# A change to a kernel

A Trainium2 kernel in Tile for eight cores. Each change is traced through the code before it is run; then its result is given, and at the end why.

## The inputs

From the reference program:

~~~python
kernel_name = 'mk_conv_seq_d2_conv_nchw256_cc1be4'
~~~

The reference program's inputs, by name, type and shape, before any split over the cores:

~~~text
x: bfloat16 [32, 256, 32, 32]
L0_conv_Wg: bfloat16 [128, 256]
L0_conv_bg: bfloat16 [128]
L0_conv_Wth: bfloat16 [128, 256]
L0_conv_bth: bfloat16 [128]
L0_conv_Wph: bfloat16 [128, 256]
L0_conv_bph: bfloat16 [128]
L0_conv_Ww: bfloat16 [256, 128]
L0_conv_bw: bfloat16 [256]
L0_conv_gamma: bfloat16 [256]
L0_conv_beta: bfloat16 [256]
L1_conv_weights: bfloat16 [256, 256, 3, 3]
L1_conv_gamma: bfloat16 [256]
L1_conv_beta: bfloat16 [256]
~~~

## The kernel

This version passes the check below.

~~~python
import ml_dtypes
import numpy as np
from concourse import mybir
from concourse.libnrt import (
    PhysicalAddress,
    get_dma_mask_from_physical,
    logical_to_physical_core_id,
)
BF16 = mybir.dt.bfloat16
F16 = mybir.dt.float16
F32 = mybir.dt.float32
AF = mybir.ActivationFunctionType
ALU = mybir.AluOpType
ET = mybir.EngineType
AX = mybir.AxisListType
GROUPS = [list(range(8))]
J = 4
HW = 1024
PW = 34
EPS = 1e-5
O_X = 0
O_U = 16384
O_YP = 28672
O_REC = 36864
O_P = 36864
O_TH = 69632
O_PH = 73728
O_G = 77824
O_YN = 81984
O_SGN = 90112
O_HS = 99328
O_UP = 108544
O_RAW = 117760
O_A = 127232
O_YC = 136576
O_V = 153664
def input_shard_spec():
    return {"x": (("core_a", "core_b", "hbm"), None, None, None)}
def kernel(tc, ins, outs):
    nc = tc.nc
    out = outs[0]
    x_in = ins["x"]
    eye = np.eye(128, dtype=np.float32)
    sel4_np = np.tile(np.eye(4, dtype=np.float32) / 8.0, (8, 1))
    sel2_np = np.tile(np.eye(2, dtype=np.float32) / 8.0, (8, 1))
    ident_d = nc.inline_tensor(eye, name="c_ident")
    identb_d = nc.inline_tensor(eye.astype(ml_dtypes.bfloat16), name="c_identb")
    sel4_d = nc.inline_tensor(sel4_np, name="c_sel4")
    sel2_d = nc.inline_tensor(sel2_np, name="c_sel2")
    with (
        tc.sbuf_pool(name="misc", bufs=1) as misc,
        tc.sbuf_pool(name="main", bufs=1) as main,
    ):
        xt = [main.tile([128, 2, HW], BF16, name=f"x{j}", offset=O_X + j * 4096) for j in range(J)]
        wsm = misc.tile([128, 3, 256], BF16, name="wsm")
        ww = misc.tile([128, 2, 128], BF16, name="ww")
        ident = misc.tile([128, 128], F32, name="ident")
        identb = misc.tile([128, 128], BF16, name="identb")
        identh = misc.tile([128, 128], F16, name="identh")
        sel4 = misc.tile([32, 4], F32, name="sel4")
        sel2 = misc.tile([16, 2], F32, name="sel2")
        vecb = misc.tile([128, 12], BF16, name="vecb")
        vec = misc.tile([128, 12], F32, name="vec")
        raw = [main.tile([128, 2304], BF16, name=f"raw{h}", offset=O_RAW + h * 4608) for h in range(2)]
        def xview(j):
            return x_in[j].rearrange("(k p) h w -> p k (h w)", p=128)
        nc.scalar.dma_start(out=identb[:], in_=identb_d[:, :])
        for i, n in enumerate(("L0_conv_Wth", "L0_conv_Wph", "L0_conv_Wg")):
            nc.scalar.dma_start(out=wsm[:, i, :], in_=ins[n][:, :])
        for k in range(2):
            nc.sync.dma_start(out=xt[0][:, k, :], in_=xview(0)[:, k, :])
        with nc.allow_non_contiguous_dma("small vectors"):
            for c, n in ((0, "L0_conv_bth"), (1, "L0_conv_bph"), (2, "L0_conv_bg")):
                nc.gpsimd.dma_start(out=vecb[:, c : c + 1], in_=ins[n].rearrange("(p o) -> p o", o=1))
        nc.gpsimd.dma_start(out=ident[:], in_=ident_d[:, :])
        nc.scalar.dma_start(out=ww[:], in_=ins["L0_conv_Ww"].rearrange("(k p) c -> p k c", p=128))
        nc.sync.dma_start(out=xt[1][:], in_=xview(1))
        wv = ins["L1_conv_weights"].rearrange("(k p) i a b -> k p (i a b)", p=128)
        for h in range(2):
            nc.sync.dma_start(out=raw[h][:], in_=wv[h])
        nc.sync.dma_start(out=xt[2][:], in_=xview(2))
        nc.sync.dma_start(out=xt[3][:], in_=xview(3))
        with nc.allow_non_contiguous_dma("small vectors"):
            for c, n in (
                (4, "L0_conv_gamma"),
                (6, "L0_conv_beta"),
                (8, "L1_conv_gamma"),
                (10, "L1_conv_beta"),
            ):
                nc.sync.dma_start(out=vecb[:, c : c + 2], in_=ins[n].rearrange("(k p) -> p k", p=128))
            nc.sync.dma_start(out=sel4[:], in_=sel4_d[:, :])
            nc.sync.dma_start(out=sel2[:], in_=sel2_d[:, :])
        nc.vector.tensor_copy(vec[:, 0:3], vecb[:, 0:3])
        nc.vector.tensor_copy(identh[:], identb[:])
        mhalf = misc.tile([128, 2], F32, name="mhalf")
        nc.gpsimd.memset(mhalf[:], -0.5)
        st1 = misc.tile([128, 2, 8, 6], F32, name="st1")
        mv1 = misc.tile([128, 2, 2], F32, name="mv1")
        ms1 = misc.tile([128, 2, 2], F32, name="ms1")
        snd1 = misc.tile([4, 128], F32, name="snd1")
        rcv1 = misc.tile([32, 128], F32, name="rcv1")
        gl1 = misc.tile([128, 4], F32, name="gl1")
        s1 = misc.tile([128, 2], F32, name="s1")
        t1 = misc.tile([128, 2], F32, name="t1")
        tmp1 = misc.tile([128, 4], F32, name="tmp1")
        asum = misc.tile([128, 2], F32, name="asum")
        alpha = misc.tile([128, 2], F32, name="alpha")
        wT = misc.tile([128, 6, 128], BF16, name="wT")
        wwT = misc.tile([128, 2, 128], BF16, name="wwT")
        yc = [main.tile([128, HW], F16, name=f"yc{j}", offset=O_YC + j * 2048) for j in range(J)]
        U = main.tile([128, 2, 12, 256], BF16, name="U", offset=O_U)
        sgn = [main.tile([128, 9, 256], BF16, name=f"sgn{h}", offset=O_SGN + h * 4608) for h in range(2)]
        hs = [main.tile([128, 9, 256], BF16, name=f"hs{h}", offset=O_HS + h * 4608) for h in range(2)]
        up = [main.tile([128, 2, 3, 256], BF16, name=f"up{h}", offset=O_UP + h * 3072) for h in range(2)]
        e02 = main.tile([128, 2, 3, 256], BF16, name="e02", offset=O_UP + 6144)
        def prep_weights(h):
            nc.scalar.activation(
                sgn[h][:].rearrange("p t i -> p i t"), raw[h][:].rearrange("p (i t) -> p i t", t=9), AF.Sign
            )
            nc.vector.tensor_reduce(asum[:, h : h + 1], raw[h][:], AX.X, ALU.add, apply_absolute_value=True)
            nc.vector.tensor_scalar_mul(alpha[:, h : h + 1], asum[:, h : h + 1], 1.0 / 2304.0)
            nc.gpsimd.tensor_scalar_mul(hs[h][:], sgn[h][:], 0.5)
            nc.gpsimd.tensor_tensor(e02[:, h], hs[h][:, 0:3], hs[h][:, 6:9], ALU.add)
            nc.gpsimd.tensor_tensor(up[h][:, 0], e02[:, h], hs[h][:, 3:6], ALU.add)
            nc.gpsimd.tensor_tensor(up[h][:, 1], e02[:, h], hs[h][:, 3:6], ALU.subtract)
        def utrans(ps_tile, h, k, grp, eng):
            pt = ps_tile(BF16, 1024)
            for e in range(6):
                kk, kx = grp * 2 + e // 3, e % 3
                isl = slice(k * 128, (k + 1) * 128)
                if kk == 0:
                    src = sgn[h][:, kx, isl]
                elif kk == 3:
                    src = sgn[h][:, 6 + kx, isl]
                else:
                    src = up[h][:, kk - 1, kx, isl]
                nc.tensor.transpose(pt[:, e * 128 : (e + 1) * 128], src, identb[:])
            dst = U[:, k, grp * 6 : grp * 6 + 6, h * 128 : (h + 1) * 128]
            srcp = pt[:, :768].rearrange("p (e o) -> p e o", o=128)
            if eng == "v":
                nc.vector.tensor_copy(dst, srcp)
            else:
                nc.scalar.copy(dst, srcp)
        with tc.psum_pool(name="psA", bufs=1) as psA:
            def mm(dtype=F32, n=512):
                return psA.tile([128, n], dtype, name="mm", tag="mm", bufs=4)
            pw = mm(BF16, 1024)
            for i in range(3):
                for k in range(2):
                    q = i * 2 + k
                    nc.tensor.transpose(pw[:, q * 128 : (q + 1) * 128], wsm[:, i, k * 128 : (k + 1) * 128], identb[:])
            nc.vector.tensor_copy(wT[:].rearrange("p a b -> p (a b)"), pw[:, :768])
            th, ph, gT, P, yn = {}, {}, {}, {}, {}
            def qkv(j):
                b = j % 2
                th[j] = main.tile([128, HW], F16, name=f"th{j}", offset=O_TH + b * 2048)
                ph[j] = main.tile([128, HW], F16, name=f"ph{j}", offset=O_PH + b * 2048)
                gT[j] = main.tile([128, 8, 129], F16, name=f"g{j}", offset=O_G + b * 2080)
                for n in range(2):
                    for dst, wi, bi in ((ph[j], 1, 1), (th[j], 0, 0)):
                        ps = mm()
                        for k in range(2):
                            nc.tensor.matmul(
                                ps[:], wT[:, wi * 2 + k, :], xt[j][:, k, n * 512 : (n + 1) * 512],
                                start=(k == 0), stop=(k == 1),
                            )
                        dsl = dst[:, n * 512 : (n + 1) * 512]
                        if wi == 0 or j == 0:
                            nc.scalar.activation(dsl, ps[:], AF.Identity, bias=vec[:, bi : bi + 1])
                        else:
                            nc.vector.tensor_scalar_add(dsl, ps[:], vec[:, bi : bi + 1])
                nc.gpsimd.memset(gT[j][:, :, 128:129], 1.0)
                for q in range(2):
                    ps = mm()
                    for t in range(4):
                        m = q * 4 + t
                        for k in range(2):
                            nc.tensor.matmul(
                                ps[:, t * 128 : (t + 1) * 128], xt[j][:, k, m * 128 : (m + 1) * 128], wT[:, 4 + k, :],
                                start=(k == 0), stop=(k == 1),
                            )
                    nc.vector.tensor_copy(
                        gT[j][:, q * 4 : q * 4 + 4, :128], ps[:].rearrange("p (t c) -> p t c", c=128)
                    )
            def ftile(j, m):
                if m == 0:
                    P[j] = main.tile([128, 8, HW], F16, name=f"P{j}", offset=O_P + (j % 2) * 16384)
                ps = psA.tile([128, HW], F32, name="f", tag="f", bufs=2)
                for n in range(2):
                    nc.tensor.matmul(
                        ps[:, n * 512 : (n + 1) * 512], ph[j][:, m * 128 : (m + 1) * 128],
                        th[j][:, n * 512 : (n + 1) * 512], start=True, stop=True,
                    )
                nc.scalar.activation(P[j][:, m, :], ps[:], AF.Exp)
            ypsum = {}
            def ytile(j, t):
                if t == 0:
                    yn[j] = main.tile([128, 8, 128], F16, name=f"yn{j}", offset=O_YN + (j % 2) * 2048)
                if t % 2 == 0:
                    ypsum[j] = mm()
                ps = ypsum[j]
                o = (t % 2) * 129
                for m in range(8):
                    nc.tensor.matmul(
                        ps[:, o : o + 129], P[j][:, m, t * 128 : (t + 1) * 128], gT[j][:, m, :],
                        start=(m == 0), stop=(m == 7),
                    )
                if t % 2 == 1:
                    v = ps[:, :258].rearrange("p (t c) -> p t c", c=129)
                    rs = misc.tile([128, 2, 1], F32, name="rs", tag="rs", bufs=4)
                    nc.vector.reciprocal(rs[:], v[:, :, 128:129])
                    nc.vector.tensor_tensor(
                        yn[j][:, t - 1 : t + 1, :], v[:, :, :128], rs[:].broadcast_to([128, 2, 128]), ALU.mult
                    )
            def wyout(j, n):
                pt = mm(F16, 1024)
                for t in range(4):
                    nc.tensor.transpose(pt[:, t * 128 : (t + 1) * 128], yn[j][:, n * 4 + t, :], identh[:])
                ysl = yc[j][:, n * 512 : (n + 1) * 512]
                nc.vector.tensor_scalar_add(ysl, pt[:, :512], vec[:, 2:3])
                for h in range(2):
                    ps = mm()
                    nc.tensor.matmul(ps[:], wwT[:, h, :], ysl, start=True, stop=True)
                    nc.vector.bn_stats(st1[:, h, j * 2 + n, :], ps[:])
            qkv(0)
            for m in range(8):
                ftile(0, m)
            pw2 = mm(BF16, 1024)
            for k in range(2):
                nc.tensor.transpose(pw2[:, k * 128 : (k + 1) * 128], ww[:, k, :], identb[:])
            nc.vector.tensor_copy(wwT[:].rearrange("p a b -> p (a b)"), pw2[:, :256])
            for j in range(J):
                if j + 1 < J:
                    qkv(j + 1)
                if j < 2:
                    prep_weights(j)
                for t in range(8):
                    if j + 1 < J:
                        ftile(j + 1, t)
                    ytile(j, t)
                    if t == 4:
                        wyout(j, 0)
                    if j == 2 and t % 2 == 1:
                        utrans(mm, 0, t // 4, (t // 2) % 2, "v")
                wyout(j, 1)
            nc.vector.tensor_copy(vec[:, 4:12], vecb[:, 4:12])
            for h in range(2):
                nc.vector.bn_aggr(mv1[:, h, :], st1[:, h, :, :].rearrange("p a b -> p (a b)"))
            nc.vector.tensor_copy(ms1[:, 0, :], mv1[:, :, 0])
            nc.vector.tensor_tensor(tmp1[:, 0:2], mv1[:, :, 0], mv1[:, :, 0], ALU.mult)
            nc.vector.tensor_tensor(ms1[:, 1, :], tmp1[:, 0:2], mv1[:, :, 1], ALU.add)
            pst = mm()
            nc.tensor.transpose(pst[:4, :128], ms1[:].rearrange("p a b -> p (a b)"), ident[:])
            nc.vector.tensor_copy(snd1[:], pst[:4, :128])
            with tc.collective(replica_groups=GROUPS, shared_outs=[rcv1[:]], sems=1) as cc:
                inc = cc.remote_dma_broadcast_einops(
                    rcv1[:], snd1[:], remote_sem=cc.sems[0], repeat="R p f -> S (R p) f"
                )
                cc.wait_inc(cc.sems[0], inc, acquire=[rcv1[:]])
            for q in range(4):
                utrans(mm, 1, q // 2, q % 2, "s")
            psr = mm()
            nc.tensor.matmul(psr[:, :4], rcv1[:], sel4[:], start=True, stop=True)
            nc.vector.tensor_copy(gl1[:], psr[:, :4])
            nc.vector.tensor_tensor(tmp1[:, 0:2], gl1[:, 0:2], gl1[:, 0:2], ALU.mult)
            nc.vector.tensor_tensor(tmp1[:, 2:4], gl1[:, 2:4], tmp1[:, 0:2], ALU.subtract)
            nc.vector.tensor_scalar(tmp1[:, 2:4], tmp1[:, 2:4], 0.0, EPS, ALU.max, ALU.add)
            nc.gpsimd.tensor_tensor(tmp1[:, 2:4], tmp1[:, 2:4], mhalf[:], ALU.pow)
            nc.vector.tensor_tensor(s1[:], tmp1[:, 2:4], vec[:, 4:6], ALU.mult)
            nc.vector.tensor_tensor(tmp1[:, 0:2], gl1[:, 0:2], s1[:], ALU.mult)
            nc.vector.tensor_tensor(t1[:], vec[:, 6:8], tmp1[:, 0:2], ALU.subtract)
        V = {}
        at = {}
        for b in range(2):
            for k in range(2):
                at[b, k] = main.tile([128, PW * PW], BF16, name=f"a{b}{k}", offset=O_A + (b * 2 + k) * 2336)
                nc.gpsimd.memset(at[b, k][:], 0.0)
        rec = main.tile([128, 7, 7, HW], BF16, name="rec", offset=O_REC)
        yp = [main.tile([128, HW], F16, name=f"yp{j}", offset=O_YP + j * 2048) for j in range(J)]
        with tc.psum_pool(name="psB", bufs=1) as psB:
            def bank():
                return psB.tile([128, 512], F32, name="M", tag="M", bufs=6)
            def residual(j):
                V[j] = main.tile([128, 2, 4, 16, PW], BF16, name=f"V{j}", offset=O_V + j * 8704)
                for k in range(2):
                    wz = psB.tile([128, HW], F32, name="wz", tag="wz", bufs=1)
                    for n in range(2):
                        nc.tensor.matmul(
                            wz[:, n * 512 : (n + 1) * 512], wwT[:, k, :], yc[j][:, n * 512 : (n + 1) * 512],
                            start=True, stop=True,
                        )
                    u = main.tile([128, HW], F32, name=f"u{j}{k}", offset=O_P + k * 4096)
                    nc.vector.scalar_tensor_tensor(
                        u[:], wz[:], s1[:, k : k + 1], xt[j][:, k, :], ALU.mult, ALU.add
                    )
                    a = at[j % 2, k][:].rearrange("p (h w) -> p h w", w=PW)
                    nc.scalar.activation(
                        a[:, 1:33, 1:33], u[:].rearrange("p (h w) -> p h w", w=32), AF.Sign, bias=t1[:, k : k + 1]
                    )
                    d = [a[:, i : i + 31 : 2, :] for i in range(4)]
                    e3 = nc.vector if j == 0 else nc.gpsimd
                    nc.vector.tensor_tensor(V[j][:, k, 1], d[1], d[2], ALU.add)
                    nc.vector.tensor_tensor(V[j][:, k, 2], d[2], d[1], ALU.subtract)
                    nc.vector.tensor_tensor(V[j][:, k, 0], d[0], d[2], ALU.subtract)
                    e3.tensor_tensor(V[j][:, k, 3], d[1], d[3], ALU.subtract)
                    nc.scalar.activation(xt[j][:, k, :], u[:], AF.Identity, bias=t1[:, k : k + 1])
            def conv(j, h, st2):
                M = []
                for kk in (1, 2, 0, 3):
                    ps = bank()
                    i = 0
                    for k in range(2):
                        for kx in range(3):
                            nc.tensor.matmul(
                                ps[:], U[:, k, kk * 3 + kx, h * 128 : (h + 1) * 128],
                                V[j][:, k, kk, :, kx : kx + 32], start=(i == 0), stop=(i == 5),
                            )
                            i += 1
                    M.append(ps)
                c1 = misc.tile([128, 512], F32, name="c1", tag="c1", bufs=2)
                ca = misc.tile([128, 512], F32, name="ca", tag="ca", bufs=1)
                nc.scalar.copy(c1[:], M[0][:])
                yv = yp[j][:].rearrange("p (t r w) -> p t r w", r=2, w=32)
                def r16(ap):
                    return ap.rearrange("p (t w) -> p t w", w=32)
                nc.vector.tensor_tensor(ca[:], c1[:], M[1][:], ALU.add)
                nc.vector.tensor_tensor(c1[:], c1[:], M[1][:], ALU.subtract)
                nc.vector.tensor_tensor(yv[:, :, 0, :], r16(ca[:]), r16(M[2][:]), ALU.add)
                nc.vector.tensor_tensor(yv[:, :, 1, :], r16(c1[:]), r16(M[3][:]), ALU.subtract)
                for n in range(2):
                    nc.vector.bn_stats(st2[:, j * 2 + n, :], yp[j][:, n * 512 : (n + 1) * 512])
            for h in range(2):
                st2 = misc.tile([128, 8, 6], F32, name=f"st2{h}")
                if h == 0:
                    residual(0)
                    residual(1)
                for j in range(J):
                    conv(j, h, st2)
                    if h == 0 and j + 2 < J:
                        residual(j + 2)
                mv2 = misc.tile([128, 2], F32, name=f"mv2{h}")
                ms2 = misc.tile([128, 2], F32, name=f"ms2{h}")
                tm2 = misc.tile([128, 4], F32, name=f"tm2{h}")
                snd2 = misc.tile([2, 128], F32, name=f"snd2{h}")
                rcv2 = misc.tile([16, 128], F32, name=f"rcv2{h}")
                gl2 = misc.tile([128, 2], F32, name=f"gl2{h}")
                s2 = misc.tile([128, 1], F32, name=f"s2{h}")
                t2 = misc.tile([128, 1], F32, name=f"t2{h}")
                al = alpha[:, h : h + 1]
                nc.gpsimd.tensor_tensor(tm2[:, 2:3], al, al, ALU.mult)
                nc.gpsimd.tensor_tensor(tm2[:, 3:4], al, vec[:, 8 + h : 9 + h], ALU.mult)
                nc.vector.bn_aggr(mv2[:], st2[:].rearrange("p a b -> p (a b)"))
                nc.vector.tensor_copy(ms2[:, 0:1], mv2[:, 0:1])
                nc.vector.scalar_tensor_tensor(
                    ms2[:, 1:2], mv2[:, 0:1], mv2[:, 0:1], mv2[:, 1:2], ALU.mult, ALU.add
                )
                pst = bank()
                nc.tensor.transpose(pst[:2, :128], ms2[:], ident[:])
                nc.vector.tensor_copy(snd2[:], pst[:2, :128])
                slots = [j if h == 0 else (4 + j if j < 3 else 0) for j in range(J)]
                with tc.collective(
                    replica_groups=GROUPS,
                    shared_outs=[rcv2[:]] + [rec[:, s] for s in slots],
                    sems=1 + 2 * J,
                ) as cc:
                    inc = cc.remote_dma_broadcast_einops(
                        rcv2[:], snd2[:], remote_sem=cc.sems[0], repeat="R p f -> S (R p) f"
                    )
                    cc.wait_inc(cc.sems[0], inc, acquire=[rcv2[:]])
                    psr = bank()
                    nc.tensor.matmul(psr[:, :2], rcv2[:], sel2[:], start=True, stop=True)
                    nc.vector.tensor_copy(gl2[:], psr[:, :2])
                    nc.vector.tensor_tensor(tm2[:, 0:1], gl2[:, 0:1], gl2[:, 0:1], ALU.mult)
                    nc.vector.tensor_tensor(tm2[:, 1:2], gl2[:, 1:2], tm2[:, 0:1], ALU.subtract)
                    nc.vector.tensor_scalar(tm2[:, 1:2], tm2[:, 1:2], 0.0, tm2[:, 2:3], ALU.max, ALU.mult)
                    nc.vector.tensor_scalar_add(tm2[:, 1:2], tm2[:, 1:2], EPS)
                    nc.gpsimd.tensor_tensor(tm2[:, 1:2], tm2[:, 1:2], mhalf[:, 0:1], ALU.pow)
                    nc.vector.tensor_tensor(s2[:], tm2[:, 1:2], tm2[:, 3:4], ALU.mult)
                    nc.vector.tensor_tensor(tm2[:, 0:1], gl2[:, 0:1], s2[:], ALU.mult)
                    nc.vector.tensor_tensor(t2[:], vec[:, 10 + h : 11 + h], tm2[:, 0:1], ALU.subtract)
                    for j in range(J):
                        vb = misc.tile([128, HW], BF16, name="vb", tag="vb", bufs=2)
                        if j % 2 == 0 and h == 1:
                            nc.vector.tensor_scalar(vb[:], yp[j][:], s2[:], t2[:], ALU.mult, ALU.add)
                        else:
                            nc.scalar.activation(vb[:], yp[j][:], AF.Identity, bias=t2[:], scale=s2[:])
                        nc.vector.tensor_tensor(xt[j][:, h, :], vb[:], xt[j][:, h, :], ALU.add)
                    ship(tc, cc, out, xt, rec, slots, h)
def ship(tc, cc, out, xt, rec, slots, h):
    nc = tc.nc
    csl = slice(h * 128, (h + 1) * 128)
    for arm in tc.SwitchCoreId([ET.Pool, ET.SP], n=128):
        r = arm.logical % 8
        base = arm.logical - r
        phys = [logical_to_physical_core_id(base + q, arm.node_id_4) for q in range(8)]
        masks = [None] + [get_dma_mask_from_physical(phys[q], phys[0]) for q in range(1, 8)]
        bits = [0] + [m.bit_count() for m in masks[1:]]
        near = [q for q in range(1, 8) if bits[q] == 16]
        far = [q for q in range(1, 8) if bits[q] != 16]
        if r == 0:
            ov = out.rearrange("(r j) c a b -> j c r (a b)", j=J)
            for j in range(J):
                nc.sync.dma_start(out=ov[j, csl, 0], in_=xt[j][:, h, :])
            for j in range(J):
                for g, ranks in enumerate((near, far)):
                    assert ranks == list(range(ranks[0], ranks[-1] + 1))
                    rsl = slice(ranks[0] - 1, ranks[-1])
                    dst = rec[:, slots[j], rsl]
                    cc.wait_inc(cc.sems[1 + 2 * j + g], sum(bits[q] for q in ranks), acquire=[dst])
                    nc.sync.dma_start(out=ov[j, csl, ranks[0] : ranks[-1] + 1], in_=dst)
        else:
            pa = PhysicalAddress.from_phys(phys[0], node_id=arm.node_id_4)
            for j in range(J):
                cc.remote_dma(
                    rec[:, slots[j], r - 1, :], xt[j][:, h, :],
                    remote_sem=cc.sems[1 + 2 * j + (r in far)], pid=pa.pnc, routing_id=pa.rid,
                    dma_engine_mask=masks[r],
                )
~~~

## The check

Each version is built for the chip and then run in the instruction-level simulator with its race detector on. The run must end, and the outputs must be finite and agree with the reference within bounds. A version can fail by a data race, a semaphore race, a deadlock, NaN or inf, wrong values, a read of memory that it has not written, or a refusal by the build. The simulator fills memory that was never written with NaN and refuses most reads of bytes that still belong to an earlier tile. Tile gives a tile its slot at its first write; tiles of one tag take their slots in the order in which the code first writes them, while other ready work may be reordered; a deadlock over slots is found when the kernel is built. The race detector takes semaphore waits and drains, with what follows from them, as order. Queue order serves between TensorE's matmuls and transposes, except in the row-tile case below; on another engine it does not order a compute instruction's write after an earlier compute instruction's read, whatever the distance. It also counts as data races, when nothing orders them, two engines on one PSUM bank and 32-partition quadrant, reads included; two matmuls from different row tiles of one tiling mode into one bank and quadrant; and two Pool instructions in which different Q7 cores both read or both write the same 16 partitions, the cores being counted from each operand's start partition. A wait on an engine's compute instruction covers its earlier compute instructions. Most reads of SBUF or PSUM bytes last written under another tensor's name are refused, padding included.

## Change 1, to the kernel above

~~~diff
--- before.py
+++ after.py
@@ -1,3 +1,4 @@
+import math
 import ml_dtypes
 import numpy as np
 from concourse import mybir
@@ -18,21 +19,26 @@
 HW = 1024
 PW = 34
 EPS = 1e-5
+G = 4
+DIRECT = 2
+NPIX = 32 * HW
 O_X = 0
 O_U = 16384
 O_YP = 28672
-O_REC = 36864
+O_ZZ = 36864
+O_REC = 53248
 O_P = 36864
 O_TH = 69632
 O_PH = 73728
 O_G = 77824
 O_YN = 81984
+O_YC = 86080
 O_SGN = 90112
 O_HS = 99328
 O_UP = 108544
 O_RAW = 117760
 O_A = 127232
-O_YC = 136576
+O_WY = 136576
 O_V = 153664
 def input_shard_spec():
     return {"x": (("core_a", "core_b", "hbm"), None, None, None)}
@@ -41,12 +47,7 @@
     out = outs[0]
     x_in = ins["x"]
     eye = np.eye(128, dtype=np.float32)
-    sel4_np = np.tile(np.eye(4, dtype=np.float32) / 8.0, (8, 1))
-    sel2_np = np.tile(np.eye(2, dtype=np.float32) / 8.0, (8, 1))
-    ident_d = nc.inline_tensor(eye, name="c_ident")
     identb_d = nc.inline_tensor(eye.astype(ml_dtypes.bfloat16), name="c_identb")
-    sel4_d = nc.inline_tensor(sel4_np, name="c_sel4")
-    sel2_d = nc.inline_tensor(sel2_np, name="c_sel2")
     with (
         tc.sbuf_pool(name="misc", bufs=1) as misc,
         tc.sbuf_pool(name="main", bufs=1) as main,
@@ -54,13 +55,10 @@
         xt = [main.tile([128, 2, HW], BF16, name=f"x{j}", offset=O_X + j * 4096) for j in range(J)]
         wsm = misc.tile([128, 3, 256], BF16, name="wsm")
         ww = misc.tile([128, 2, 128], BF16, name="ww")
-        ident = misc.tile([128, 128], F32, name="ident")
         identb = misc.tile([128, 128], BF16, name="identb")
         identh = misc.tile([128, 128], F16, name="identh")
-        sel4 = misc.tile([32, 4], F32, name="sel4")
-        sel2 = misc.tile([16, 2], F32, name="sel2")
-        vecb = misc.tile([128, 12], BF16, name="vecb")
-        vec = misc.tile([128, 12], F32, name="vec")
+        vecb = misc.tile([128, 16], BF16, name="vecb")
+        vec = misc.tile([128, 16], F32, name="vec")
         raw = [main.tile([128, 2304], BF16, name=f"raw{h}", offset=O_RAW + h * 4608) for h in range(2)]
         def xview(j):
             return x_in[j].rearrange("(k p) h w -> p k (h w)", p=128)
@@ -72,7 +70,6 @@
         with nc.allow_non_contiguous_dma("small vectors"):
             for c, n in ((0, "L0_conv_bth"), (1, "L0_conv_bph"), (2, "L0_conv_bg")):
                 nc.gpsimd.dma_start(out=vecb[:, c : c + 1], in_=ins[n].rearrange("(p o) -> p o", o=1))
-        nc.gpsimd.dma_start(out=ident[:], in_=ident_d[:, :])
         nc.scalar.dma_start(out=ww[:], in_=ins["L0_conv_Ww"].rearrange("(k p) c -> p k c", p=128))
         nc.sync.dma_start(out=xt[1][:], in_=xview(1))
         wv = ins["L1_conv_weights"].rearrange("(k p) i a b -> k p (i a b)", p=128)
@@ -81,33 +78,34 @@
         nc.sync.dma_start(out=xt[2][:], in_=xview(2))
         nc.sync.dma_start(out=xt[3][:], in_=xview(3))
         with nc.allow_non_contiguous_dma("small vectors"):
-            for c, n in (
-                (4, "L0_conv_gamma"),
-                (6, "L0_conv_beta"),
-                (8, "L1_conv_gamma"),
-                (10, "L1_conv_beta"),
-            ):
+            for c, n in ((4, "L0_conv_gamma"), (6, "L0_conv_beta")):
                 nc.sync.dma_start(out=vecb[:, c : c + 2], in_=ins[n].rearrange("(k p) -> p k", p=128))
-            nc.sync.dma_start(out=sel4[:], in_=sel4_d[:, :])
-            nc.sync.dma_start(out=sel2[:], in_=sel2_d[:, :])
+            for c, n in ((8, "L1_conv_gamma"), (12, "L1_conv_beta")):
+                for half in range(2):
+                    nc.sync.dma_start(
+                        out=vecb[half * 64 : half * 64 + 64, c : c + 4], in_=ins[n].rearrange("(g p) -> p g", p=64)
+                    )
         nc.vector.tensor_copy(vec[:, 0:3], vecb[:, 0:3])
         nc.vector.tensor_copy(identh[:], identb[:])
         mhalf = misc.tile([128, 2], F32, name="mhalf")
         nc.gpsimd.memset(mhalf[:], -0.5)
         st1 = misc.tile([128, 2, 8, 6], F32, name="st1")
         mv1 = misc.tile([128, 2, 2], F32, name="mv1")
-        ms1 = misc.tile([128, 2, 2], F32, name="ms1")
-        snd1 = misc.tile([4, 128], F32, name="snd1")
-        rcv1 = misc.tile([32, 128], F32, name="rcv1")
-        gl1 = misc.tile([128, 4], F32, name="gl1")
+        rcv1 = misc.tile([128, 8, 4], F32, name="rcv1")
+        gl1 = misc.tile([128, 2, 2], F32, name="gl1")
         s1 = misc.tile([128, 2], F32, name="s1")
         t1 = misc.tile([128, 2], F32, name="t1")
-        tmp1 = misc.tile([128, 4], F32, name="tmp1")
+        tmp1 = misc.tile([128, 2], F32, name="tmp1")
+        nm1 = misc.tile([128, 2], F32, name="nm1")
         asum = misc.tile([128, 2], F32, name="asum")
-        alpha = misc.tile([128, 2], F32, name="alpha")
+        asg = misc.tile([128, 4], F32, name="asg")
+        en = misc.tile([128, 4], F32, name="en")
+        acc = misc.tile([128, G, 12], F32, name="acc")
+        nc.gpsimd.memset(acc[:], 0.0)
+        W1 = misc.tile([128, 2, 3, 64], BF16, name="W1")
         wT = misc.tile([128, 6, 128], BF16, name="wT")
         wwT = misc.tile([128, 2, 128], BF16, name="wwT")
-        yc = [main.tile([128, HW], F16, name=f"yc{j}", offset=O_YC + j * 2048) for j in range(J)]
+        wy = [main.tile([128, 2, HW], F16, name=f"wy{j}", offset=O_WY + j * 4096) for j in range(J)]
         U = main.tile([128, 2, 12, 256], BF16, name="U", offset=O_U)
         sgn = [main.tile([128, 9, 256], BF16, name=f"sgn{h}", offset=O_SGN + h * 4608) for h in range(2)]
         hs = [main.tile([128, 9, 256], BF16, name=f"hs{h}", offset=O_HS + h * 4608) for h in range(2)]
@@ -118,7 +116,6 @@
                 sgn[h][:].rearrange("p t i -> p i t"), raw[h][:].rearrange("p (i t) -> p i t", t=9), AF.Sign
             )
             nc.vector.tensor_reduce(asum[:, h : h + 1], raw[h][:], AX.X, ALU.add, apply_absolute_value=True)
-            nc.vector.tensor_scalar_mul(alpha[:, h : h + 1], asum[:, h : h + 1], 1.0 / 2304.0)
             nc.gpsimd.tensor_scalar_mul(hs[h][:], sgn[h][:], 0.5)
             nc.gpsimd.tensor_tensor(e02[:, h], hs[h][:, 0:3], hs[h][:, 6:9], ALU.add)
             nc.gpsimd.tensor_tensor(up[h][:, 0], e02[:, h], hs[h][:, 3:6], ALU.add)
@@ -141,6 +138,15 @@
                 nc.vector.tensor_copy(dst, srcp)
             else:
                 nc.scalar.copy(dst, srcp)
+        def w1trans(ps_tile):
+            pt = ps_tile(BF16, 1024)
+            for k in range(2):
+                for kx in range(3):
+                    e = k * 3 + kx
+                    nc.tensor.transpose(
+                        pt[:, e * 64 : e * 64 + 64], sgn[0][0:64, 3 + kx, k * 128 : (k + 1) * 128], identb[0:64, 0:64]
+                    )
+            nc.vector.tensor_copy(W1[:].rearrange("p a b c -> p (a b c)"), pt[:, :384])
         with tc.psum_pool(name="psA", bufs=1) as psA:
             def mm(dtype=F32, n=512):
                 return psA.tile([128, n], dtype, name="mm", tag="mm", bufs=4)
@@ -216,12 +222,14 @@
                 pt = mm(F16, 1024)
                 for t in range(4):
                     nc.tensor.transpose(pt[:, t * 128 : (t + 1) * 128], yn[j][:, n * 4 + t, :], identh[:])
-                ysl = yc[j][:, n * 512 : (n + 1) * 512]
+                yc = main.tile([128, 512], F16, name=f"yc{j}{n}", offset=O_YC + (j * 2 + n) % 3 * 1024)
+                ysl = yc[:]
                 nc.vector.tensor_scalar_add(ysl, pt[:, :512], vec[:, 2:3])
                 for h in range(2):
                     ps = mm()
                     nc.tensor.matmul(ps[:], wwT[:, h, :], ysl, start=True, stop=True)
                     nc.vector.bn_stats(st1[:, h, j * 2 + n, :], ps[:])
+                    nc.scalar.copy(wy[j][:, h, n * 512 : (n + 1) * 512], ps[:])
             qkv(0)
             for m in range(8):
                 ftile(0, m)
@@ -242,153 +250,213 @@
                         wyout(j, 0)
                     if j == 2 and t % 2 == 1:
                         utrans(mm, 0, t // 4, (t // 2) % 2, "v")
+                    if j == 2 and t == 6:
+                        w1trans(mm)
                 wyout(j, 1)
-            nc.vector.tensor_copy(vec[:, 4:12], vecb[:, 4:12])
+            nc.vector.tensor_copy(vec[:, 4:16], vecb[:, 4:16])
+            nc.vector.tensor_scalar_mul(vec[:, 4:6], vec[:, 4:6], math.sqrt(8.0))
+            nc.vector.tensor_scalar_mul(vec[:, 8:12], vec[:, 8:12], math.sqrt(NPIX))
             for h in range(2):
                 nc.vector.bn_aggr(mv1[:, h, :], st1[:, h, :, :].rearrange("p a b -> p (a b)"))
-            nc.vector.tensor_copy(ms1[:, 0, :], mv1[:, :, 0])
-            nc.vector.tensor_tensor(tmp1[:, 0:2], mv1[:, :, 0], mv1[:, :, 0], ALU.mult)
-            nc.vector.tensor_tensor(ms1[:, 1, :], tmp1[:, 0:2], mv1[:, :, 1], ALU.add)
-            pst = mm()
-            nc.tensor.transpose(pst[:4, :128], ms1[:].rearrange("p a b -> p (a b)"), ident[:])
-            nc.vector.tensor_copy(snd1[:], pst[:4, :128])
+            nc.vector.tensor_tensor(tmp1[:], mv1[:, :, 0], mv1[:, :, 0], ALU.mult)
+            nc.vector.tensor_tensor(mv1[:, :, 1], tmp1[:], mv1[:, :, 1], ALU.add)
             with tc.collective(replica_groups=GROUPS, shared_outs=[rcv1[:]], sems=1) as cc:
                 inc = cc.remote_dma_broadcast_einops(
-                    rcv1[:], snd1[:], remote_sem=cc.sems[0], repeat="R p f -> S (R p) f"
+                    rcv1[:], mv1[:].rearrange("p a b -> p (a b)"), remote_sem=cc.sems[0], repeat="R p f -> S p R f"
                 )
                 cc.wait_inc(cc.sems[0], inc, acquire=[rcv1[:]])
             for q in range(4):
                 utrans(mm, 1, q // 2, q % 2, "s")
-            psr = mm()
-            nc.tensor.matmul(psr[:, :4], rcv1[:], sel4[:], start=True, stop=True)
-            nc.vector.tensor_copy(gl1[:], psr[:, :4])
-            nc.vector.tensor_tensor(tmp1[:, 0:2], gl1[:, 0:2], gl1[:, 0:2], ALU.mult)
-            nc.vector.tensor_tensor(tmp1[:, 2:4], gl1[:, 2:4], tmp1[:, 0:2], ALU.subtract)
-            nc.vector.tensor_scalar(tmp1[:, 2:4], tmp1[:, 2:4], 0.0, EPS, ALU.max, ALU.add)
-            nc.gpsimd.tensor_tensor(tmp1[:, 2:4], tmp1[:, 2:4], mhalf[:], ALU.pow)
-            nc.vector.tensor_tensor(s1[:], tmp1[:, 2:4], vec[:, 4:6], ALU.mult)
-            nc.vector.tensor_tensor(tmp1[:, 0:2], gl1[:, 0:2], s1[:], ALU.mult)
-            nc.vector.tensor_tensor(t1[:], vec[:, 6:8], tmp1[:, 0:2], ALU.subtract)
+            with nc.allow_non_contiguous_dma("small vectors"):
+                for half in range(2):
+                    for q in range(2):
+                        nc.sync.dma_start(
+                            out=asg[half * 64 : half * 64 + 64, q::2], in_=asum[q * 64 : q * 64 + 64, :]
+                        )
+            nc.gpsimd.tensor_scalar_mul(asg[:], asg[:], 1.0 / (2304.0 * math.sqrt(EPS * NPIX)))
+            nc.gpsimd.tensor_tensor(asg[:], asg[:], asg[:], ALU.mult)
+            nc.vector.tensor_reduce(
+                gl1[:].rearrange("p a b -> p (a b)"), rcv1[:].rearrange("p r f -> p f r"), AX.X, ALU.add
+            )
+            nc.vector.tensor_scalar_mul(nm1[:], gl1[:, :, 0], -0.125)
+            nc.vector.tensor_tensor(tmp1[:], nm1[:], gl1[:, :, 0], ALU.mult)
+            nc.vector.tensor_tensor(tmp1[:], tmp1[:], gl1[:, :, 1], ALU.add)
+            nc.vector.tensor_scalar(tmp1[:], tmp1[:], 0.0, 8.0 * EPS, ALU.max, ALU.add)
+            nc.gpsimd.tensor_tensor(tmp1[:], tmp1[:], mhalf[:], ALU.pow)
+            nc.vector.tensor_tensor(s1[:], tmp1[:], vec[:, 4:6], ALU.mult)
+            nc.vector.tensor_tensor(t1[:], nm1[:], s1[:], ALU.mult)
+            nc.vector.tensor_tensor(t1[:], t1[:], vec[:, 6:8], ALU.add)
         V = {}
         at = {}
         for b in range(2):
             for k in range(2):
                 at[b, k] = main.tile([128, PW * PW], BF16, name=f"a{b}{k}", offset=O_A + (b * 2 + k) * 2336)
                 nc.gpsimd.memset(at[b, k][:], 0.0)
-        rec = main.tile([128, 7, 7, HW], BF16, name="rec", offset=O_REC)
-        yp = [main.tile([128, HW], F16, name=f"yp{j}", offset=O_YP + j * 2048) for j in range(J)]
+        rec = main.tile([128, 12, 7, 512], BF16, name="rec", offset=O_REC)
+        zz = [main.tile([128, G, 512], BF16, name=f"zz{j}", offset=O_ZZ + j * 4096) for j in range(J)]
         with tc.psum_pool(name="psB", bufs=1) as psB:
             def bank():
-                return psB.tile([128, 512], F32, name="M", tag="M", bufs=6)
-            def residual(j):
-                V[j] = main.tile([128, 2, 4, 16, PW], BF16, name=f"V{j}", offset=O_V + j * 8704)
+                return psB.tile([128, 512], F32, name="M", tag="M", bufs=8)
+            def aview(j, k):
+                return at[j % 2, k][:].rearrange("p (h w) -> p h w", w=PW)
+            def residual(j, k):
+                vt = misc.tile([128, HW], F16, name="vt", tag="vt", bufs=2)
+                nc.vector.tensor_scalar(vt[:], wy[j][:, k, :], s1[:, k : k + 1], t1[:, k : k + 1], ALU.mult, ALU.add)
+                z = xt[j][:, k, :]
+                nc.vector.tensor_tensor(z, vt[:], z, ALU.add)
+                nc.scalar.activation(aview(j, k)[:, 1:33, 1:33], z.rearrange("p (h w) -> p h w", w=32), AF.Sign)
+                for half in range(2):
+                    for q in range(2):
+                        nc.sync.dma_start(
+                            out=zz[j][half * 64 : half * 64 + 64, k * 2 + q, :],
+                            in_=xt[j][q * 64 : q * 64 + 64, k, half * 512 : half * 512 + 512],
+                        )
+            def wino_in(j, k):
+                if k == 0:
+                    V[j] = main.tile([128, 2, 4, 16, PW], BF16, name=f"V{j}", offset=O_V + j * 8704)
+                a = aview(j, k)
+                d = [a[:, i : i + 31 : 2, :] for i in range(4)]
+                nc.vector.tensor_tensor(V[j][:, k, 1], d[1], d[2], ALU.add)
+                nc.vector.tensor_tensor(V[j][:, k, 2], d[2], d[1], ALU.subtract)
+                nc.vector.tensor_tensor(V[j][:, k, 0], d[0], d[2], ALU.subtract)
+                nc.gpsimd.tensor_tensor(V[j][:, k, 3], d[1], d[3], ALU.subtract)
+            def ypt(g, j):
+                return main.tile([128, 512], F16, name=f"yp{g}{j}", offset=O_YP + (g % 2) * 4096 + j * 1024)
+            yp = {}
+            def conv_direct(g, j):
+                assert g == 0
+                ps = bank()
+                i = 0
                 for k in range(2):
-                    wz = psB.tile([128, HW], F32, name="wz", tag="wz", bufs=1)
-                    for n in range(2):
-                        nc.tensor.matmul(
-                            wz[:, n * 512 : (n + 1) * 512], wwT[:, k, :], yc[j][:, n * 512 : (n + 1) * 512],
-                            start=True, stop=True,
-                        )
-                    u = main.tile([128, HW], F32, name=f"u{j}{k}", offset=O_P + k * 4096)
-                    nc.vector.scalar_tensor_tensor(
-                        u[:], wz[:], s1[:, k : k + 1], xt[j][:, k, :], ALU.mult, ALU.add
-                    )
-                    a = at[j % 2, k][:].rearrange("p (h w) -> p h w", w=PW)
-                    nc.scalar.activation(
-                        a[:, 1:33, 1:33], u[:].rearrange("p (h w) -> p h w", w=32), AF.Sign, bias=t1[:, k : k + 1]
-                    )
-                    d = [a[:, i : i + 31 : 2, :] for i in range(4)]
-                    e3 = nc.vector if j == 0 else nc.gpsimd
-                    nc.vector.tensor_tensor(V[j][:, k, 1], d[1], d[2], ALU.add)
-                    nc.vector.tensor_tensor(V[j][:, k, 2], d[2], d[1], ALU.subtract)
-                    nc.vector.tensor_tensor(V[j][:, k, 0], d[0], d[2], ALU.subtract)
-                    e3.tensor_tensor(V[j][:, k, 3], d[1], d[3], ALU.subtract)
-                    nc.scalar.activation(xt[j][:, k, :], u[:], AF.Identity, bias=t1[:, k : k + 1])
-            def conv(j, h, st2):
-                M = []
-                for kk in (1, 2, 0, 3):
+                    a = aview(j, k)
+                    for ky in range(3):
+                        for kx in range(3):
+                            w = W1[:, k, kx, :] if ky == 1 else U[:, k, (9 if ky else 0) + kx, 0:64]
+                            for half in range(2):
+                                nc.tensor.matmul(
+                                    ps[half * 64 : half * 64 + 64, :], w,
+                                    a[:, half * 16 + ky : half * 16 + ky + 16, kx : kx + 32],
+                                    start=(i == 0), stop=(i == 17), tile_position=(0, 64 * half),
+                                )
+                            i += 1
+                y = yp[g, j] = ypt(g, j)
+                nc.scalar.activation(y[:], ps[:], AF.Copy, accum_out=acc[:, g, 2 * j : 2 * j + 1])
+                sq = misc.tile([128, 512], F16, name="sq", tag="sq", bufs=1)
+                nc.scalar.activation(sq[:], ps[:], AF.Square, accum_out=acc[:, g, 8 + j : 9 + j])
+            def conv(g, j):
+                M = {}
+                for pair in ((1, 2), (0, 3)):
                     ps = bank()
-                    i = 0
-                    for k in range(2):
-                        for kx in range(3):
-                            nc.tensor.matmul(
-                                ps[:], U[:, k, kk * 3 + kx, h * 128 : (h + 1) * 128],
-                                V[j][:, k, kk, :, kx : kx + 32], start=(i == 0), stop=(i == 5),
-                            )
-                            i += 1
-                    M.append(ps)
-                c1 = misc.tile([128, 512], F32, name="c1", tag="c1", bufs=2)
-                ca = misc.tile([128, 512], F32, name="ca", tag="ca", bufs=1)
-                nc.scalar.copy(c1[:], M[0][:])
-                yv = yp[j][:].rearrange("p (t r w) -> p t r w", r=2, w=32)
-                def r16(ap):
+                    for o, kk in enumerate(pair):
+                        M[kk] = ps[:, o * 256 : o * 256 + 256]
+                        i = 0
+                        for k in range(2):
+                            for kx in range(3):
+                                for half in range(2):
+                                    nc.tensor.matmul(
+                                        ps[half * 64 : half * 64 + 64, o * 256 : o * 256 + 256],
+                                        U[:, k, kk * 3 + kx, g * 64 : g * 64 + 64],
+                                        V[j][:, k, kk, half * 8 : half * 8 + 8, kx : kx + 32],
+                                        start=(i == 0), stop=(i == 5), tile_position=(0, 64 * half),
+                                    )
+                                i += 1
+                c1 = misc.tile([128, 256], F32, name="c1", tag="c1", bufs=2)
+                ca = misc.tile([128, 256], F32, name="ca", tag="ca", bufs=1)
+                nc.scalar.copy(c1[:], M[1])
+                y = yp[g, j] = ypt(g, j)
+                yv = y[:].rearrange("p (t r w) -> p t r w", r=2, w=32)
+                def r8(ap):
                     return ap.rearrange("p (t w) -> p t w", w=32)
-                nc.vector.tensor_tensor(ca[:], c1[:], M[1][:], ALU.add)
-                nc.vector.tensor_tensor(c1[:], c1[:], M[1][:], ALU.subtract)
-                nc.vector.tensor_tensor(yv[:, :, 0, :], r16(ca[:]), r16(M[2][:]), ALU.add)
-                nc.vector.tensor_tensor(yv[:, :, 1, :], r16(c1[:]), r16(M[3][:]), ALU.subtract)
-                for n in range(2):
-                    nc.vector.bn_stats(st2[:, j * 2 + n, :], yp[j][:, n * 512 : (n + 1) * 512])
-            for h in range(2):
-                st2 = misc.tile([128, 8, 6], F32, name=f"st2{h}")
-                if h == 0:
-                    residual(0)
-                    residual(1)
-                for j in range(J):
-                    conv(j, h, st2)
-                    if h == 0 and j + 2 < J:
-                        residual(j + 2)
-                mv2 = misc.tile([128, 2], F32, name=f"mv2{h}")
-                ms2 = misc.tile([128, 2], F32, name=f"ms2{h}")
-                tm2 = misc.tile([128, 4], F32, name=f"tm2{h}")
-                snd2 = misc.tile([2, 128], F32, name=f"snd2{h}")
-                rcv2 = misc.tile([16, 128], F32, name=f"rcv2{h}")
-                gl2 = misc.tile([128, 2], F32, name=f"gl2{h}")
-                s2 = misc.tile([128, 1], F32, name=f"s2{h}")
-                t2 = misc.tile([128, 1], F32, name=f"t2{h}")
-                al = alpha[:, h : h + 1]
-                nc.gpsimd.tensor_tensor(tm2[:, 2:3], al, al, ALU.mult)
-                nc.gpsimd.tensor_tensor(tm2[:, 3:4], al, vec[:, 8 + h : 9 + h], ALU.mult)
-                nc.vector.bn_aggr(mv2[:], st2[:].rearrange("p a b -> p (a b)"))
-                nc.vector.tensor_copy(ms2[:, 0:1], mv2[:, 0:1])
+                nc.vector.tensor_tensor(ca[:], c1[:], M[2], ALU.add)
+                nc.vector.tensor_tensor(c1[:], c1[:], M[2], ALU.subtract)
                 nc.vector.scalar_tensor_tensor(
-                    ms2[:, 1:2], mv2[:, 0:1], mv2[:, 0:1], mv2[:, 1:2], ALU.mult, ALU.add
+                    yv[:, :, 0, :], r8(ca[:]), 0.0, r8(M[0]), ALU.add, ALU.add,
+                    accum_out=acc[:, g, 2 * j : 2 * j + 1],
                 )
-                pst = bank()
-                nc.tensor.transpose(pst[:2, :128], ms2[:], ident[:])
-                nc.vector.tensor_copy(snd2[:], pst[:2, :128])
-                slots = [j if h == 0 else (4 + j if j < 3 else 0) for j in range(J)]
+                nc.vector.scalar_tensor_tensor(
+                    yv[:, :, 1, :], r8(c1[:]), 0.0, r8(M[3]), ALU.add, ALU.subtract,
+                    accum_out=acc[:, g, 2 * j + 1 : 2 * j + 2],
+                )
+                sq = misc.tile([128, 512], F16, name="sq", tag="sq", bufs=1)
+                nc.scalar.activation(sq[:], y[:], AF.Square, accum_out=acc[:, g, 8 + j : 9 + j])
+            def unit(g, j):
+                if g == 0 and j < DIRECT:
+                    conv_direct(g, j)
+                else:
+                    conv(g, j)
+            residual(0, 0)
+            residual(0, 1)
+            unit(0, 0)
+            nc.vector.reciprocal(en[:], asg[:])
+            residual(1, 0)
+            residual(1, 1)
+            unit(0, 1)
+            wino_in(0, 0)
+            wino_in(0, 1)
+            residual(2, 0)
+            residual(2, 1)
+            wino_in(2, 0)
+            wino_in(2, 1)
+            wino_in(1, 0)
+            wino_in(1, 1)
+            residual(3, 0)
+            residual(3, 1)
+            unit(0, 2)
+            wino_in(3, 0)
+            wino_in(3, 1)
+            unit(0, 3)
+            for g in range(G):
+                rcv2 = misc.tile([128, 2, 8, 12], F32, name=f"rcv2{g}")
+                gl2 = misc.tile([128, 2], F32, name=f"gl2{g}")
+                tm2 = misc.tile([128, 2], F32, name=f"tm2{g}")
+                s2 = misc.tile([128, 1], F32, name=f"s2{g}")
+                t2 = misc.tile([128, 1], F32, name=f"t2{g}")
+                slots = [(g * 4 + j) % 12 for j in range(J)]
                 with tc.collective(
                     replica_groups=GROUPS,
                     shared_outs=[rcv2[:]] + [rec[:, s] for s in slots],
                     sems=1 + 2 * J,
                 ) as cc:
-                    inc = cc.remote_dma_broadcast_einops(
-                        rcv2[:], snd2[:], remote_sem=cc.sems[0], repeat="R p f -> S (R p) f"
-                    )
+                    inc = 0
+                    for dst in range(2):
+                        for src in range(2):
+                            inc += cc.remote_dma_broadcast_einops(
+                                rcv2[dst * 64 : dst * 64 + 64, src], acc[src * 64 : src * 64 + 64, g, :],
+                                remote_sem=cc.sems[0], repeat="R p f -> S p R f",
+                            )
                     cc.wait_inc(cc.sems[0], inc, acquire=[rcv2[:]])
-                    psr = bank()
-                    nc.tensor.matmul(psr[:, :2], rcv2[:], sel2[:], start=True, stop=True)
-                    nc.vector.tensor_copy(gl2[:], psr[:, :2])
-                    nc.vector.tensor_tensor(tm2[:, 0:1], gl2[:, 0:1], gl2[:, 0:1], ALU.mult)
-                    nc.vector.tensor_tensor(tm2[:, 1:2], gl2[:, 1:2], tm2[:, 0:1], ALU.subtract)
-                    nc.vector.tensor_scalar(tm2[:, 1:2], tm2[:, 1:2], 0.0, tm2[:, 2:3], ALU.max, ALU.mult)
-                    nc.vector.tensor_scalar_add(tm2[:, 1:2], tm2[:, 1:2], EPS)
+                    if g + 1 < G:
+                        unit(g + 1, 0)
+                    nc.vector.tensor_reduce(
+                        gl2[:, 0:1], rcv2[:, :, :, 0:8].rearrange("p a r f -> p (a r) f"), AX.XY, ALU.add
+                    )
+                    nc.vector.tensor_reduce(
+                        gl2[:, 1:2], rcv2[:, :, :, 8:12].rearrange("p a r f -> p (a r) f"), AX.XY, ALU.add
+                    )
+                    nc.vector.tensor_scalar_mul(tm2[:, 0:1], gl2[:, 0:1], -1.0 / NPIX)
+                    nc.vector.scalar_tensor_tensor(
+                        tm2[:, 1:2], tm2[:, 0:1], gl2[:, 0:1], gl2[:, 1:2], ALU.mult, ALU.add
+                    )
+                    nc.vector.tensor_scalar(tm2[:, 1:2], tm2[:, 1:2], 0.0, en[:, g : g + 1], ALU.max, ALU.add)
                     nc.gpsimd.tensor_tensor(tm2[:, 1:2], tm2[:, 1:2], mhalf[:, 0:1], ALU.pow)
-                    nc.vector.tensor_tensor(s2[:], tm2[:, 1:2], tm2[:, 3:4], ALU.mult)
-                    nc.vector.tensor_tensor(tm2[:, 0:1], gl2[:, 0:1], s2[:], ALU.mult)
-                    nc.vector.tensor_tensor(t2[:], vec[:, 10 + h : 11 + h], tm2[:, 0:1], ALU.subtract)
+                    nc.vector.tensor_tensor(s2[:], tm2[:, 1:2], vec[:, 8 + g : 9 + g], ALU.mult)
+                    nc.vector.scalar_tensor_tensor(
+                        t2[:], tm2[:, 0:1], s2[:], vec[:, 12 + g : 13 + g], ALU.mult, ALU.add
+                    )
                     for j in range(J):
-                        vb = misc.tile([128, HW], BF16, name="vb", tag="vb", bufs=2)
-                        if j % 2 == 0 and h == 1:
-                            nc.vector.tensor_scalar(vb[:], yp[j][:], s2[:], t2[:], ALU.mult, ALU.add)
+                        vb = misc.tile([128, 512], BF16, name="vb", tag="vb", bufs=2)
+                        if j % 2 == 0:
+                            nc.vector.tensor_scalar(vb[:], yp[g, j][:], s2[:], t2[:], ALU.mult, ALU.add)
                         else:
-                            nc.scalar.activation(vb[:], yp[j][:], AF.Identity, bias=t2[:], scale=s2[:])
-                        nc.vector.tensor_tensor(xt[j][:, h, :], vb[:], xt[j][:, h, :], ALU.add)
-                    ship(tc, cc, out, xt, rec, slots, h)
-def ship(tc, cc, out, xt, rec, slots, h):
+                            nc.scalar.activation(vb[:], yp[g, j][:], AF.Identity, bias=t2[:], scale=s2[:])
+                        nc.vector.tensor_tensor(zz[j][:, g, :], vb[:], zz[j][:, g, :], ALU.add)
+                    ship(tc, cc, out, zz, rec, slots, g)
+                if g + 1 < G:
+                    for j in range(1, J):
+                        unit(g + 1, j)
+def ship(tc, cc, out, zz, rec, slots, g):
     nc = tc.nc
-    csl = slice(h * 128, (h + 1) * 128)
+    csl = slice(g * 64, (g + 1) * 64)
     for arm in tc.SwitchCoreId([ET.Pool, ET.SP], n=128):
         r = arm.logical % 8
         base = arm.logical - r
@@ -400,19 +468,26 @@
         if r == 0:
             ov = out.rearrange("(r j) c a b -> j c r (a b)", j=J)
             for j in range(J):
-                nc.sync.dma_start(out=ov[j, csl, 0], in_=xt[j][:, h, :])
+                for half in range(2):
+                    nc.sync.dma_start(
+                        out=ov[j, csl, 0, half * 512 : half * 512 + 512], in_=zz[j][half * 64 : half * 64 + 64, g, :]
+                    )
             for j in range(J):
-                for g, ranks in enumerate((near, far)):
+                for q, ranks in enumerate((near, far)):
                     assert ranks == list(range(ranks[0], ranks[-1] + 1))
                     rsl = slice(ranks[0] - 1, ranks[-1])
                     dst = rec[:, slots[j], rsl]
-                    cc.wait_inc(cc.sems[1 + 2 * j + g], sum(bits[q] for q in ranks), acquire=[dst])
-                    nc.sync.dma_start(out=ov[j, csl, ranks[0] : ranks[-1] + 1], in_=dst)
+                    cc.wait_inc(cc.sems[1 + 2 * j + q], sum(bits[a] for a in ranks), acquire=[dst])
+                    for half in range(2):
+                        nc.sync.dma_start(
+                            out=ov[j, csl, ranks[0] : ranks[-1] + 1, half * 512 : half * 512 + 512],
+                            in_=rec[half * 64 : half * 64 + 64, slots[j], rsl],
+                        )
         else:
             pa = PhysicalAddress.from_phys(phys[0], node_id=arm.node_id_4)
             for j in range(J):
                 cc.remote_dma(
-                    rec[:, slots[j], r - 1, :], xt[j][:, h, :],
+                    rec[:, slots[j], r - 1, :], zz[j][:, g, :],
                     remote_sem=cc.sems[1 + 2 * j + (r in far)], pid=pa.pnc, routing_id=pa.rid,
                     dma_engine_mask=masks[r],
                 )
~~~

### Trace

1. Hunks in order.
- Constants: `G`, `DIRECT`, `NPIX`, `O_ZZ`, `O_YC`, `O_WY`; `O_REC` moves to 53248.
- `ident`, `sel4`, `sel2` go; `vecb` and `vec` widen to 16 columns; L1 gamma and beta load per 64 channels into both halves.
- `rcv1` becomes [128,8,4]; `asg`, `en`, `acc`, `W1`, `nm1` are new; `yc` becomes a rotating tile and `wy` stores the Ww product.
- `w1trans` uses tag `mm`; `wyout` gains a ScalarE copy from the bank that `bn_stats` reads.
- The first collective broadcasts `mv1`; its statistics are re-derived.
- Part B: `rec` [128,12,7,512], `zz`, tag M with 8 bufs, split `residual` and `wino_in`, `conv_direct`, half-split `conv`, four collectives.
- `ship`: two half DMAs per store to `out`; rank 0's own stores and the sends are sourced from `zz`.

2. Address map. `zz` is 36864..53248. `rec` is 12·7168 = 86016 bytes, to 139264. `at` is 127232..136576, `wy` 136576..152960, V 153664..188480. Does `rec` destroy `at` or `wy0`? Slots 10 (124928..132096) and 11 (132096..139264) overlap them. `slots = [(g * 4 + j) % 12 ...]` gives 0–3, 4–7, 8–11, 0–3, so those two are first shipped at g=2. The last read of `wy0` is in `residual(0, 1)` and the last of `at` in `wino_in(3, 1)`, both before collective 0. Each collective lists its slots in `shared_outs`. Slots 0–3 return at g=3, after rank 0's reads in g=0, listed again there.

3. Other overlays. The `yc` ring at 86080 takes 3072 bytes, ending at 89152, below `O_SGN` 90112; YN ends at 86080. `yp` is 28672 + (g%2)·4096 + j·1024, ending at 36864 = `O_ZZ`. yp for g+1, written inside collective g, lies in the other parity from the yp[g, j] still being read.

4. Misc space. Removed: `ident`, `snd1`, `snd2`, the larger `c1`, `ca` and `vb`. Added: `vt` 4096, `sq` 1024, `rcv2` 4·768, `W1` 768. Both totals are about 19–20 KB per partition, so growth is negligible.

5. `w1trans`. Input [64,128] with a 64×64 identity gives [128,64]; six blocks fill 384 columns, and W1 is 2·3·64 = 384. Rows 0:64 of `sgn[0]` are the channels of group 0. `conv_direct` uses U kk=0 for ky=0 and `9 + kx` (kk=3) for ky=2, which `utrans` filled from `sgn` taps 0 and 2; ky=1 takes W1, filled from `3 + kx`. `assert g == 0` matches `DIRECT`.

6. PSUM in part B. psA used 4+2·2 banks and psB uses 8, so the count fits. In `conv_direct` half 0 writes partitions 0–63 and half 1 64–127 of one bank, interleaved. Does one `start` clear the other's bits? The Trainium skill's PSUM page limits the clearing to the bank × quadrants written; these quadrants differ. They are column tiles with K=128, a single row tile, so the row-tile rule does not apply. In `conv`, o=0 finishes all 6 accumulations in both halves before o=1 starts; clearing bits leaves its data.

7. Bank conflicts between engines. In `conv`, M[1] and M[2] share a bank: ScalarE copies M[1], VectorE reads M[2]. `ca = c1 + M[2]` needs `c1`, which that copy produces, so the order is a data dependency. In `wyout`, `bn_stats` on VectorE and `nc.scalar.copy(wy..., ps[:])` read one bank with no data dependency; Tile serializes any same-bank pair of two engines within a tensor. That closes it.

8. Layer 1 algebra. `mv1` holds (h, mean), (h, mean²+var). Summed over 8 ranks, nm1 = −Σmean/8 and nm1·Σmean + ΣE2 = 8·var. Adding 8·EPS, taking the power −0.5 and multiplying by gamma·√8 gives gamma/√(var+eps). t1 = −mean·s1 + beta. Correct.

9. Layer 2 algebra. `asg[..., q::2]` receives asum[q half, h] at column 2h+q = g. Scaled and squared it is alpha²/(EPS·N); `en` is EPS·N/alpha². Σy² − (Σy)²/N + en, to −0.5, times gamma·√N, equals gamma/√(var+eps/alpha²), as before. N = 32·1024. `acc` columns 0–7 are sums (direct units leave 2j+1 zero from the memset), 8–11 squares. Both src halves reach both dst halves: 4 broadcasts on `sems[0]`, with `inc` summed and a single wait for the total.

10. Order of `at`. at[0]: residual 0, unit(0,0), wino_in(0), then residual 2. at[1]: residual 1, unit(0,1), then `wino_in(1, ...)` before `residual(3, ...)`. Unit (0,2) has V2, (0,3) V3, (1,0) V0. No overwritten plane is read.

11. Shapes of halves. `V[..., half*8 : half*8+8]` gives 8 row pairs = 16 rows, matching `zz[half*64.., g, 512]` and `ov[..., half*512 ...]`. `zz` group k·2+q takes xt partitions q·64, k. The renamed inner `q` in `ship` and `sum(bits[a] ...)` keep the right counts.

12. Precision and range. V and U are small multiples of 0.5; y is an integer, exact in fp16 to 2048. `z` is rounded to bf16 before Sign; this keeps the sign except where fp16 rounding already erased the difference, a rare event. Can `sq`, F16, overflow? |y| ≥ 256 gives 65536, beyond fp16. With 2304 ±1 terms the deviation is about 48, so 256 lies at 5.3 deviations; over 8.4 million values about one case is plausible. `sq` is never read, and the accumulator adds the fp32 results per the Trainium skill's activation-table page, so the statistics stay finite. Whether an inf in unread scratch is reported is not shown.

13. Slots. `c1` 2, `ca` 1, `sq` 1, `vt` 2, `vb` 2: each is consumed within its own unit. `unit(g+1, 0)` inside a collective takes two M banks whose readers do not depend on that collective's wait. No cycle appears.

14. Operand legality. Each `scalar_tensor_tensor` has one PSUM input; GpSimd touches only SBUF; accumulators are fp32. The exact reduce rule of VectorE's `accum_out` with `ALU.subtract` as op1 is not stated; no printed line shows a fault.

15. Weighing: no certain fault was found. The riskiest new access is `rec` slots 10–11 over `at` and `wy0`, closed by the last reads of `at` and `wy0`, both before collective 0. Residual doubts are `sq` overflow (E) and the `accum_out` semantics (F). The forecast is a pass.

Verdict before the run: it passes the check (chance of passing: 70 in 100).

### Result

The version passed the check.

## Why change 1 passed

A near version deadlocked:

~~~text
concourse.bass_interp.DeadlockException: Deadlock detected!
Tile yc11_623 (needed by I-624, InstTensorScalarPtr from kernel.py::227) is waiting for a slot of tag 'offset=89152 bytes=1024 bufs=1 align_bytes=32' of pool 'main' (bufs=1); live tiles on the bytes of that tag's free slots: sgn0_158.
If tiles on the same bytes must be live at the same time, give one of them other bytes, for example with offset= or a larger ring window.
Core 0, ins I-626, InstMatmult from kernel.py::230 deadlocked waiting for instruction I-624, InstTensorScalarPtr from kernel.py::227 to complete in instruction I-626
[cut]
~~~

From that version to this one:

~~~diff
--- before.py
+++ after.py
@@ -223,5 +223,5 @@
                 for t in range(4):
                     nc.tensor.transpose(pt[:, t * 128 : (t + 1) * 128], yn[j][:, n * 4 + t, :], identh[:])
-                yc = main.tile([128, 512], F16, name=f"yc{j}{n}", offset=O_YC + (j * 2 + n) % 4 * 1024)
+                yc = main.tile([128, 512], F16, name=f"yc{j}{n}", offset=O_YC + (j * 2 + n) % 3 * 1024)
                 ysl = yc[:]
                 nc.vector.tensor_scalar_add(ysl, pt[:, :512], vec[:, 2:3])
~~~

The place that the near version broke is the rotating scratch in `wyout`: `yc = main.tile([128, 512], F16, ..., offset=O_YC + (j * 2 + n) % 3 * 1024)`. `O_YC` is 86080, so the three slots start at 86080, 87104 and 88128 and end at 89152, below `O_SGN` = 90112, where `sgn0` lies.

The near version used `% 4`. For j=1, n=1 the index is 3, so the slot starts at 89152, the offset in the message, and runs to 90176. That takes the first 64 bytes of `sgn0`, which the message names as the live tile. `prep_weights(0)` writes `sgn[0]` at j=0; `utrans(mm, 0, ...)` and `w1trans` still read it at j=2. The write to `yc11` therefore needs bytes that are freed only by later transposes. The message shows the blocked `InstTensorScalarPtr` and the `InstMatmult` waiting for it; that the later TensorE work stands behind that matmul is likely, from the code order.

With `% 3`, j=1, n=1 reuses 86080, last held by `yc00`, whose readers are the two matmuls of `wyout(0, 0)`, long issued. The rule comes from the message: tiles on the same bytes cannot be live together.

The trace in hindsight. Step 3 decided it: "The `yc` ring at 86080 takes 3072 bytes, ending at 89152, below `O_SGN` 90112" is exact (86080 + 3·1024 = 89152). It did not spell out that `sgn0` stays live until j=2. Step 4 holds: the printed `misc` tiles, each rounded up to 32 bytes per partition, sum to about 20,200 bytes before and 20,400 after, so the growth is negligible, and its `rcv2` figure is right (2·8·12·4 = 768). Step 13 omitted `yc` among the rotating slots, the one that the near version broke. The pass settles the doubts of steps 12 and 14 for this check: no reported inf from `sq`, and `accum_out` with `ALU.subtract` gave accepted values in the simulator. Step 14 rested on an `accum_out` rule; chip behaviour there is not run. Its "Each `scalar_tensor_tensor` has one PSUM input" is false as worded: the two in `conv` have one, while the two that form `tm2` and `t2` have none. At most one is what the rule asks, so the conclusion stands.

To carry over. When a full-size buffer becomes a ring at fixed offsets, compute the end of the last slot in bytes against the next tile's offset, and check whether that neighbour is still to be read by later work.
